# A change to a kernel

A Trainium2 kernel in Tile. Each change is traced through the code before it is run; then its result is given, and at the end why.

## The inputs

The reference program's inputs, by name, type and shape:

~~~text
L0_attn_x: float32 [2, 1024, 512]
L0_attn_Wq: float32 [512, 512]
L0_attn_bq: float32 [512]
L0_attn_Wkv: float32 [512, 128]
L0_attn_bkv: float32 [128]
L0_ffn_w1: float32 [1408, 512]
L0_ffn_w2: float32 [1408, 512]
L0_ffn_w3: float32 [512, 1408]
L1_attn_q_w: float32 [512, 512]
L1_attn_kv_w: float32 [256, 512]
L1_attn_c_w: float32 [512, 512]
L1_ffn_w_gate: float32 [512, 2048]
L1_ffn_w_up: float32 [512, 2048]
L1_ffn_w_down: float32 [2048, 512]
~~~

## The kernel

This version passes the check below. Parts that the changes do not touch are left out, as marked.

~~~python
import math
from contextlib import ExitStack
import concourse.bass as bass
import concourse.tile as tile
from concourse import mybir
from concourse.masks import make_causal_mask, make_identity
from concourse._compat import with_exitstack
F32 = mybir.dt.float32
BF16 = mybir.dt.bfloat16
F32R = mybir.dt.float32r
I32 = mybir.dt.int32
AF = mybir.ActivationFunctionType
ALU = mybir.AluOpType
AX = mybir.AxisListType
PSUM = bass.MemoryType.PSUM
P = 128
GT = 4
EPS_LN = 1e-5
@with_exitstack
def two_layer_sandwich(
    ctx: ExitStack,
    tc: tile.TileContext,
# ... lines 23 to 41 left out
):
    nc = tc.nc
    B, T, D = x.shape
    NT = B * T // P
    NG = NT // GT
    TB = T // P
    DC = D // P
    GW = GT * P
    H0 = f0_w1.shape[1]
    HC = H0 // P
    NS = f1_wd.shape[0]
    FF = NS * 4 * P
    xf = x.flatten_outer_dims().rearrange("(t p) d -> p t d", p=P)
    of = out.flatten_outer_dims().rearrange("(t p) d -> p t d", p=P)
    keep = ctx.enter_context(tc.tile_pool(name="keep", bufs=1))
    ps = ctx.enter_context(tc.tile_pool(name="ps", bufs=4, space=PSUM))
    n_o, n_ring = [0], [0]
    def ps_a(name):
        return ps.tile([P, 512], F32, tag="a", name=name)
    def ps_v(name):
        return ps.tile([P, 512], F32, tag="v", name=name, bufs=1)
    def ps_o(name):
        n_o[0] += 1
        if n_o[0] % 4 == 0:
            return ps_v(name)
        return ps.tile([P, 512], F32, tag="o", name=name, bufs=3)
    def ring(name, dtype=F32, shape=(P, 512)):
        n_ring[0] += 1
        if (n_ring[0] - 1) % 7 % 2:
            return ps.tile(list(shape), dtype, tag="o", name=name, bufs=3)
        return ps.tile(list(shape), dtype, tag="a", name=name)
    def ring8(name):
        n_ring[0] += 1
        k = (n_ring[0] - 1) % 8
        if k == 7:
            return ps_v(name)
        if k % 2:
            return ps.tile([P, 512], F32, tag="o", name=name, bufs=3)
        return ps_a(name)
    bank = [ps_a]
    ident = keep.tile([P, P], F32, tag="ident", name="ident")
    make_identity(nc, ident)
    ones = keep.tile([P, P], F32, tag="ones", name="ones")
    nc.gpsimd.memset(ones, 1.0)
    eps_t = keep.tile([P, 1], F32, tag="eps", name="eps_t")
    nc.gpsimd.memset(eps_t, EPS_LN)
    warm = keep.tile([P, 1], F32, tag="warm", name="warm")
    nc.scalar.activation(warm, eps_t, AF.Sqrt)
    x_sb = keep.tile([P, NT, D], F32, tag="x", name="x_sb")
    aw_stack, l0_stack, p0_stack = ExitStack(), ExitStack(), ExitStack()
    p0 = p0_stack.enter_context(tc.tile_pool(name="p0", bufs=1, side="right"))
    w0 = l0_stack.enter_context(tc.tile_pool(name="w0", bufs=1))
    s0 = l0_stack.enter_context(tc.tile_pool(name="s0", bufs=2))
    wq0 = p0.tile([P, DC, D], F32, tag="wq0", name="wq0")
    nc.scalar.dma_start(out=wq0, in_=a0_wq.rearrange("(c p) f -> p c f", p=P))
    wkv0 = p0.tile([P, DC, P], F32, tag="wkv0", name="wkv0")
    nc.scalar.dma_start(out=wkv0, in_=a0_wkv.rearrange("(c p) f -> p c f", p=P))
    w1 = w0.tile([P, DC, H0], F32R, tag="w1", name="w1")
    w2 = w0.tile([P, DC, H0], F32R, tag="w2", name="w2")
    w3 = w0.tile([P, HC, D], F32R, tag="w3", name="w3")
    def big(name, dtype):
        return s0.tile([P, DC * H0], dtype, tag="raw", name=name)
    def load_x(t0, t1):
        for t in range(t0, t1):
            nc.sync.dma_start(out=x_sb[:, t, :], in_=xf[:, t, :])
    def load_w(src, name):
        raw = big(f"raw_{name}", F32)
        s = src.rearrange("(c p) f -> p c f", p=P)
        n, f = s.shape[1:]
        for c in range(0, n, max(1, n // DC)):
            e = min(n, c + max(1, n // DC))
            nc.sync.dma_start(
                out=raw[:, c * f : e * f].rearrange("p (c f) -> p c f", f=f), in_=s[:, c:e, :]
            )
        return raw
    load_x(0, GT)
    bias = p0.tile([64, D + P], F32R, tag="bias", name="bias")
    ones_r = p0.tile([64, P], F32R, tag="ones_r", name="ones_r")
    braw = s0.tile([P, 2 * GW], F32, tag="hl", name="braw", bufs=4)[:64, : D + P]
    bhi = s0.tile([P, 2 * GW], F32R, tag="hl", name="bhi", bufs=4)[:64, : D + P]
# ... lines 122 to 133 left out
    def ln_stats(pool, srcs, name, roots=True):
        n = len(srcs)
        st = pool.tile([P, n, 6], F32, tag=f"st{n}", name=f"st_{name}")
        mv = pool.tile([P, n, 2], F32, tag=f"mv{n}", name=f"mv_{name}", bufs=4)
        rs = pool.tile([P, n], F32, tag=f"rs{n}", name=f"rs_{name}", bufs=4)
# ... lines 139 to 146 left out
    def inverse_root(pool, mv, n, name, rs=None):
        if rs is None:
            rs = pool.tile([P, n], F32, tag=f"rs{n}", name=f"rs_{name}", bufs=4)
        v = pool.tile([P, 2, n], F32, tag=f"nv{n}", name=f"nv_{name}", bufs=1)
        y = pool.tile([P, n], I32, tag=f"ny{n}", name=f"ny_{name}", bufs=1)
# ... lines 152 to 155 left out
        for _ in range(3):
# ... lines 157 to 160 left out
    def ln_apply(dst, src, mv, rs, k):
        nc.vector.tensor_scalar(
            dst, src, mv[:, k, 0:1], rs[:, k : k + 1], ALU.subtract, ALU.mult
        )
    def minus_mean(pool, mv, rs, n):
        nb = pool.tile([P, n], F32, tag=f"nb{n}", name=f"nb{n}", bufs=4)
        nc.vector.scalar_tensor_tensor(nb, mv[:, :, 0], -1.0, rs, ALU.mult, ALU.mult)
        return nb
    def transpose4(src, pt):
        for c in range(4):
            nc.tensor.transpose(pt[:, c * P : (c + 1) * P], src[:, c * P : (c + 1) * P], ident)
    def ln_residual(pool, src, t, name):
        mv, rs = ln_stats(pool, [src], name)
        tmp = pool.tile([P, D], F32, tag="tmp", name=f"tmp_{name}")
        ln_apply(tmp, src, mv, rs, 0)
        nc.gpsimd.tensor_tensor(x_sb[:, t, :], x_sb[:, t, :], tmp, ALU.add)
    NGRP, HPG, HD = 4, 8, 16
    NA = NGRP * HPG
    full = [P, NGRP, HPG, HD]
    ln0, scs, kvs = {}, {}, {}
    def l0_stats(g, ks=range(GT)):
        srcs = [x_sb[:, GT * g + k, :] for k in ks]
        mv, rs = ln_stats(s0, srcs, f"a0_{g}_{ks[0]}")
        for n, k in enumerate(ks):
            ln0[GT * g + k] = (mv, rs, n)
    xTs = {}
    def l0_pre(t):
        xn = s0.tile([P, D], F32, tag="xn", name=f"xna_{t}")
        ln_apply(xn, x_sb[:, t, :], *ln0.pop(t))
        pt = ps_o(f"pt_a0_{t}")
        transpose4(xn, pt)
        xTs[t] = p0.tile([P, DC, P], F32, tag="xT", name=f"xT_{t}", bufs=2)
        nc.scalar.copy(xTs[t].rearrange("p c t -> p (c t)"), pt)
    def l0_post(t):
# ... lines 195 to 200 left out
        kv = p0.tile([P, NGRP, 2, HD], F32, tag="kv", name=f"kv_{t}", bufs=NT - GT)
        nc.scalar.copy(kv.rearrange("p g s d -> p (g s d)"), pkv[:, :P])
        qk = p0.tile([P, NGRP, HPG, HD], F32, tag="qk", name=f"qk_{t}", bufs=2)
# ... lines 204 to 208 left out
        if k == 0:
            scs[g] = p0.tile([P, GT * NA, 1], F32, tag="sc", name=f"sc_{g}", bufs=NG)
# ... lines 211 to 215 left out
    def l0_softmax(g):
        sc = scs.pop(g)
        mx = p0.tile([P, GT * NA], F32, tag="mx", name=f"mx_{g}", bufs=1)
        nc.vector.tensor_reduce(mx, sc, AX.X, ALU.max)
        at = p0.tile([P, GT * NA, 1], F32, tag="at", name=f"at_{g}", bufs=1)
        nc.vector.tensor_tensor(at, sc, mx.unsqueeze(2), ALU.subtract)
        nc.scalar.activation(at, at, AF.Exp, scale=1.0 / math.sqrt(HD))
        sm = p0.tile([P, GT * NA], F32, tag="mx", name=f"sm_{g}", bufs=1)
        nc.vector.tensor_reduce(sm, at, AX.X, ALU.add)
        nc.vector.reciprocal(sm, sm)
        nc.vector.tensor_tensor(at, at, sm.unsqueeze(2), ALU.mult)
        return at
    def l0_values(g, at):
        x = Half()
        x.ao = []
        for k in range(GT):
            ao = p0.tile([P, D], F32, tag="ao", name=f"ao_{g}_{k}", bufs=GT)
# ... lines 233 to 242 left out
    def l0_add(g, x):
        for k in range(GT):
            ln_apply(x.ao[k], x.ao[k], x.mv, x.rs, k)
            xt = x_sb[:, GT * g + k, :]
            nc.gpsimd.tensor_tensor(xt, xt, x.ao[k], ALU.add)
    class Half:
        pass
    NQC = H0
    def junk_tile(name):
        return s0.tile([P, 2, GW], F32, tag="hl", name=name, bufs=4).rearrange("p s t -> p (s t)").bitcast(BF16)
    def quant_sums(raw, name):
        part = s0.tile([P, DC], F32, tag="part", name=f"part_{name}")
        for c in range(DC):
            nc.scalar.activation(
                junk_tile(f"abs_{name}_{c}")[:, :NQC], raw[:, c * NQC : (c + 1) * NQC], AF.Abs,
                accum_out=part[:, c : c + 1],
            )
        return part
    def quant_limits(part, name, pt):
        nc.tensor.matmul(pt[:, :DC], ones, part, start=True, stop=True)
        tot = s0.tile([P, 1], F32, tag="tot", name=f"tot_{name}")
        nc.vector.tensor_reduce(tot, pt[:, :DC], AX.X, ALU.add)
        th = s0.tile([P, 2], F32, tag="th", name=f"th_{name}", bufs=3)
        half = 0.5 / (P * DC * NQC)
        nc.vector.tensor_scalar(th[:, 0:1], tot, half, 0.5e-8, ALU.mult, ALU.add)
        nc.vector.tensor_scalar(th[:, 1:2], th[:, 0:1], -1.0, None, ALU.mult)
        return th
    def quant_apply(wt, raw, th, c):
        w = raw[:, c * NQC : (c + 1) * NQC]
        neg = junk_tile(f"neg_{c}")[:, :NQC]
        nc.vector.tensor_scalar(neg, w, th[:, 1:2], None, ALU.is_lt)
        nc.vector.scalar_tensor_tensor(
            wt.rearrange("p c f -> p (c f)")[:, c * NQC : (c + 1) * NQC],
            w, th[:, 0:1], neg, ALU.is_gt, ALU.subtract,
        )
    def l0_xT_stats(g):
        x = Half()
        x.g = g
        x.mv, x.rs = ln_stats(s0, [x_sb[:, GT * g + k, :] for k in range(GT)], f"f0_{g}")
        x.T = big(f"xTg_{g}", F32R)[:, : 2 * DC * GW].rearrange("p (s c t) -> p s c t", s=2, c=DC)
        x.n = {}
        return x
    def l0_xT_norm(x, k):
        x.n[k] = s0.tile([P, D], F32, tag="xn", name=f"xnf_{x.g}_{k}")
        ln_apply(x.n[k], x_sb[:, GT * x.g + k, :], x.mv, x.rs, k)
    def l0_xT(x, ks, pts):
        for k, pt in zip(ks, pts):
            transpose4(x.n.pop(k), pt)
        for k, pt in zip(ks, pts):
            src = pt.rearrange("p (c t) -> p c t", c=DC)
            cols = slice(k * P, (k + 1) * P)
            nc.scalar.copy(x.T[:, 0, :, cols], src)
            nc.vector.tensor_tensor(
                x.T[:, 1, :, cols], src, x.T[:, 0, :, cols].bitcast(F32), ALU.subtract
            )
    def l0_hidden(g, hc, xT):
# ... lines 299 to 307 left out
        h = s0.tile([P, GW], F32, tag="h", name=f"h0_{g}_{hc}")
        nc.scalar.activation(h, p1, AF.Sigmoid)
        nc.vector.tensor_tensor(h, h, p2, ALU.mult)
        hl = s0.tile([P, 2, GW], F32R, tag="hl", name=f"hl0_{g}_{hc}", bufs=4)
# ... lines 312 to 315 left out
    def l0_out(g, hc, hl):
# ... lines 317 to 324 left out
        if hc == HC - 1:
            po = pos0.pop(g)
            last = g == NG - 1
            pool = aw if last else s0
            mv, rs = ln_stats(pool, po, f"f0o_{g}")
            if last:
                nb = minus_mean(aw, mv, rs, GT)
            for k in range(GT):
                tmp = pool.tile([P, D], F32, tag="xn", name=f"tmp_{g}_{k}", bufs=2)
                if last and k % 2:
                    nc.scalar.activation(
                        tmp, po[k], AF.Identity, scale=rs[:, k : k + 1], bias=nb[:, k : k + 1]
                    )
                else:
                    ln_apply(tmp, po[k], mv, rs, k)
                xt = x_sb[:, GT * g + k, :]
                nc.gpsimd.tensor_tensor(xt, xt, tmp, ALU.add)
    NU = FF // (2 * P)
    HW = GW // 2
    dw = ctx.enter_context(tc.tile_pool(name="dw", bufs=2 * NU, space=bass.MemoryType.DRAM))
    kept, kept_down, pieces = {}, {}, []
    def left_piece(pool, tag, bufs, n, i):
        w = pool.tile([P, 8, 2, P], F32, tag=tag, name=f"wl_{n}_{i}", bufs=bufs)
        nc.sync.dma_start(
            out=w[:, 0:4].rearrange("p b c m -> p (b c m)"), in_=(f1_wg, f1_wu)[i][n]
        )
        kept[n, i] = dw.tile([P, 4, 2, P], F32, tag="kept", name=f"kept_{n}_{i}")
        a11, a12, a22, a21, s1_, s2_, s4_ = (w[:, k] for k in range(7))
        return kept[n, i], w, (
            (s1_, a21, a22, ALU.add), (s2_, s1_, a11, ALU.subtract),
            (a21, a11, a21, ALU.subtract), (s4_, a12, s2_, ALU.subtract),
        )
    def right_piece(pool, tag, bufs, S, j):
        w = pool.tile([P, 8, HW], F32, tag=tag, name=f"wr_{S}_{j}", bufs=bufs)
        nc.sync.dma_start(
            out=w[:, 0:4], in_=f1_wd[S].rearrange("p (b j d) -> p b j d", b=4, j=2)[:, :, j, :]
        )
        if j == 0:
            kept_down[S] = dw.tile([P, 4, 2, HW], F32, tag="keptd", name=f"keptd_{S}", bufs=NS)
        b11, b21, b22, b12, t1, t2, t4 = (w[:, k] for k in range(7))
        return kept_down[S][:, :, j, :], w, (
            (t1, b12, b11, ALU.subtract), (t2, b22, t1, ALU.subtract),
            (b12, b22, b12, ALU.subtract), (t4, b21, t2, ALU.subtract),
        )
# ... lines 369 to 371 left out
    def begin_piece(pool, tag, bufs):
        f, a, b = pieces.pop(0)
        begun.append(f(pool, tag, bufs, a, b))
    def end_piece(k=None):
        if begun:
            to, w, ops = begun[0]
            for op in ops if k is None else ops[k : k + 1]:
                nc.gpsimd.tensor_tensor(*op)
            if k is None or k == 3:
                nc.gpsimd.dma_start(out=to, in_=w[:, 3:7])
                begun.pop(0)
    NH, NKV, DK = 16, 4, 32
    REP = NH // NKV
    QK = D + NKV * DK
    NQ = T // GW
    dq = ctx.enter_context(
        tc.tile_pool(name="dq", bufs=B * NQ, space=bass.MemoryType.DRAM)
    )
    def transposed(src, pt, n=4):
        for c in range(n):
            nc.tensor.transpose(pt[:, c * P : (c + 1) * P], src[:, c * P : (c + 1) * P], ident)
# ... lines 393 to 396 left out
    def a1_start(b):
        st = Batch()
        st.b = b
        st.d, st.k, st.v = {}, {}, {}
        st.ln = {}
        st.oT = {}
        return st
    done = {}
    batches = {}
    def batch(b):
        if b not in batches:
            batches[b] = a1_start(b)
        return batches[b]
    def a1_stats(st, G):
        tiles = [x_sb[:, st.b * TB + G * GT + k, :] for k in range(GT)]
        mv, rs = ln_stats(aw, tiles, f"a1_{st.b}_{G}", roots=False)
        st.ln[G] = mv, rs, minus_mean(aw, mv, rs, GT)
    waiting_adds = []
    hold_adds = [False]
    def soon(f):
        if hold_adds[0]:
            waiting_adds.append(f)
        else:
            f()
    def flush():
        while waiting_adds:
            waiting_adds.pop(0)()
    def project_parts(st, i, on_act=False):
        nm = f"{st.b}_{i}"
        h = Task()
        G, ig = divmod(i, GT)
        cols = slice(ig * P, (ig + 1) * P)
        def first():
            if ig == 0:
                st.d[G] = dq.tile([2, P, NKV + 1, GW], F32, tag="dq", name=f"dq_{nm}")
                pool = aw if st.b == 0 else s1
                st.v[G] = pool.tile([P, GT, NKV * DK], F32, tag="v", name=f"v_{nm}", bufs=NQ)
                if G not in st.ln:
                    a1_stats(st, G)
            mv, rs, nb = st.ln[G]
            xn = aw.tile([P, D], F32, tag="xn", name=f"xn1_{nm}", bufs=2)
            if on_act:
                nc.scalar.activation(
                    xn, x_sb[:, st.b * TB + i, :], AF.Identity, scale=rs[:, ig : ig + 1],
                    bias=nb[:, ig : ig + 1],
                )
            else:
                ln_apply(xn, x_sb[:, st.b * TB + i, :], mv, rs, ig)
            pt = bank[0](f"pxt_{nm}")
            transposed(xn, pt)
            h.xT = aw.tile([P, DC, P], F32, tag="xT", name=f"xT1_{nm}", bufs=2)
            nc.scalar.copy(h.xT.rearrange("p c t -> p (c t)"), pt)
        def second():
# ... lines 450 to 455 left out
            for c in range(DC):
# ... lines 457 to 459 left out
                )
            nc.scalar.copy(st.v[G][:, ig, :], pkv[:, NKV * DK : 2 * NKV * DK])
            h.ra = aw.tile([P, NH + NKV, DK], F32, tag="ra", name=f"ra_{nm}", bufs=2)
            rbs = [
                aw.tile([P, NKV, DK], F32, tag="rbk", name=f"rbk_{nm}"),
                aw.tile([P, D], F32, tag="xn", name=f"rbq_{nm}", bufs=2)
                .rearrange("p (h f) -> p h f", f=DK),
            ]
            for h0, n, ps_qk, ct, sit, rb_h in (
                (NH, NKV, pkv, cos_t, sin_t, rbs[0]), (0, NH, pq, cosq_t, sinq_t, rbs[1])
            ):
                src = ps_qk[:, : n * DK].rearrange("p (h f) -> p h f", f=DK)
# ... lines 472 to 482 left out
        def third():
# ... lines 484 to 488 left out
            hi, lo = [
                aw.tile([P, NKV + 1, P], F32R, tag=f"hl{n}", name=f"hl{n}_{nm}") for n in range(2)
            ]
            for pt, c0, c1 in ((pk, NKV, NKV + 1), (pq, 0, NKV)):
                src = pt[:, : (c1 - c0) * P].rearrange("p (c t) -> p c t", t=P)
                nc.scalar.copy(hi[:, c0:c1, :], src)
# ... lines 495 to 500 left out
    with tc.manual_schedule(engines={mybir.EngineType.PE, mybir.EngineType.Pool}):
# ... lines 502 to 528 left out
        at = l0_softmax(0)
# ... lines 530 to 536 left out
        l0_pre(10)
        l0_stats(3)
        l0_post(9)
        l0_pre(11)
        quant_apply(w2, raw2, th2, 0)
        l0_post(10)
        xs = l0_xT_stats(0)
        l0_pre(12)
        quant_apply(w2, raw2, th2, 1)
        l0_post(11)
        l0_pre(13)
        quant_apply(w2, raw2, th2, 2)
        l0_post(12)
        l0_pre(14)
        quant_apply(w2, raw2, th2, 3)
        part3 = quant_sums(raw3, "w3")
        l0_post(13)
        l0_pre(15)
        l0_xT_norm(xs, 0)
        l0_xT_norm(xs, 1)
        l0_post(14)
        l0_xT(xs, (0, 1), [ps_o(f"pt_f0_{k}") for k in (0, 1)])
        l0_xT_norm(xs, 2)
        l0_xT_norm(xs, 3)
        th3 = quant_limits(part3, "w3", ps_o("psum_w3"))
        l0_post(15)
        l0_xT(xs, (2, 3), [ps_o(f"pt_f0_{k}") for k in (2, 3)])
        pend = []
        def outs(n):
            for _ in range(n):
                l0_out(*pend.pop(0))
        for g in range(NG):
            nxt = None
            for hc in range(HC):
                pend.append((g, hc, l0_hidden(g, hc, xs.T)))
                if g == 0 and hc == 0:
                    for c in range(DC):
                        quant_apply(w3, raw3, th3, c)
                if g == NG - 1 and hc == HC - 1:
                    parts[GT][1]()
                    parts[GT + 1][0]()
                    parts[GT + 1][1]()
                    parts[GT + 2][0]()
                if hc == HC - 1:
                    outs(2)
                elif hc != 2 and (g > 0 or hc > 2):
                    outs(1)
                if g + 1 < NG:
                    if hc == 2:
                        at = l0_softmax(g + 1)
                        ao = l0_values(g + 1, at)
                    if hc == 3:
                        l0_add(g + 1, ao)
                    if hc == 4:
                        nxt = l0_xT_stats(g + 1)
                    if hc in (6, 7):
                        for k in (0, 1):
                            l0_xT_norm(nxt, 2 * (hc - 6) + k)
                    if hc in (7, 8):
                        ks = (2 * (hc - 7), 2 * (hc - 7) + 1)
                        l0_xT(nxt, ks, [ps_a(f"pt_f{g + 1}_{k}") for k in ks])
                else:
                    if hc == 0:
                        for G in range(NQ):
                            a1_stats(batch(0), G)
                        parts = [project_parts(batch(0), i, on_act=i > GT + 1) for i in range(TB)]
                    if 1 <= hc <= 2 * GT:
                        if hc % 2:
                            parts[hc // 2][0]()
                            if hc > 1:
                                parts[hc // 2 - 1][2]()
                        else:
                            parts[hc // 2 - 1][1]()
                    elif hc == 2 * GT + 1:
                        parts[GT - 1][2]()
                        done[0] = GT
                        parts[GT][0]()
                step = HC * g + hc
                if step <= HC * (NG - 2) + 3:
                    if step % 3 == 2:
                        end_piece()
                    elif step % 3 == 0 and step < HC * (NG - 2) + 2:
                        begin_piece(p0, "wq0", 1)
                if g == NG - 2 and hc == 4:
                    p0_stack.close()
                    aw = aw_stack.enter_context(tc.tile_pool(name="aw", bufs=1, side="right"))
                    wq1 = aw.tile([P, DC, D], F32, tag="wq1", name="wq1")
                    wkv1 = aw.tile([P, DC, 256], F32, tag="wkv1", name="wkv1")
                    nc.sync.dma_start(out=wq1, in_=a1_wq.rearrange("(c p) f -> p c f", p=P))
                    nc.sync.dma_start(out=wkv1, in_=a1_wkv.rearrange("(c p) f -> p c f", p=P))
                    cos_t = aw.tile([P, TB, 32], F32, tag="cos", name="cos_t")
                    sin_t = aw.tile([P, TB, 32], F32, tag="sin", name="sin_t")
                    nc.sync.dma_start(out=cos_t, in_=rope_cos.rearrange("(t p) f -> p t f", p=P))
                    nc.sync.dma_start(out=sin_t, in_=rope_sin.rearrange("(t p) f -> p t f", p=P))
                    cosq_t = aw.tile([P, TB, 32], F32, tag="cosq", name="cosq_t")
                    sinq_t = aw.tile([P, TB, 32], F32, tag="sinq", name="sinq_t")
                    nc.sync.dma_start(out=cosq_t, in_=ropeq_cos.rearrange("(t p) f -> p t f", p=P))
                    nc.sync.dma_start(out=sinq_t, in_=ropeq_sin.rearrange("(t p) f -> p t f", p=P))
            xs = nxt
        outs(len(pend))
    l0_stack.close()
    at_stack = ExitStack()
    wc_pool = at_stack.enter_context(tc.tile_pool(name="wc", bufs=1))
    s1 = at_stack.enter_context(tc.tile_pool(name="s1", bufs=2))
    wc1 = wc_pool.tile([P, DC, D], F32, tag="wc1", name="wc1")
    nc.sync.dma_start(out=wc1, in_=a1_wc.rearrange("(c p) f -> p c f", p=P))
    identb = wc_pool.tile([P, P], BF16, tag="identb", name="identb")
    nc.vector.tensor_copy(identb, ident)
    cmaskb = wc_pool.tile([P, P], BF16, tag="cmaskb", name="cmaskb")
    cmask = s1.tile([P, D], F32, tag="xn", name="cmask", bufs=1)[:, :P]
    make_causal_mask(nc, cmask, mask_val=-3.0e38)
    nc.vector.tensor_copy(cmaskb, cmask)
    onesb = wc_pool.tile([P, P], BF16, tag="onesb", name="onesb")
    nc.gpsimd.memset(onesb, 1.0)
    pms = []
    for k in range(2):
        pm = wc_pool.tile([P, GT, REP, DK], BF16, tag=f"pm{k}", name=f"pm{k}")
        nc.gpsimd.memset(pm, 0.0)
        pms.append(pm)
    n_pm = 0
    def in_pieces(m, name):
        nonlocal n_pm
        pm = pms[n_pm % 2]
        n_pm += 1
        r1 = s1.tile([P, GT, REP], F32, tag="r1", name=f"r1_{name}")
        nc.vector.tensor_copy(pm[:, :, :, 0], m)
        nc.vector.tensor_tensor(r1, m, pm[:, :, :, 0], ALU.subtract)
        nc.vector.tensor_copy(pm[:, :, :, 1], r1)
        nc.vector.tensor_tensor(pm[:, :, :, 2], r1, pm[:, :, :, 1], ALU.subtract)
        return pm
    def pieces_T(pm, name):
        pt = ring(f"pmt_{name}", BF16, (P, GT, P))
        for ii in range(GT):
            nc.tensor.transpose(pt[:, ii, :], pm[:, ii, :, :].rearrange("p r f -> p (r f)"), identb)
        mT = s1.tile([P, GW], BF16, tag="mT", name=f"mT_{name}")
        nc.scalar.copy(mT, pt.rearrange("p i t -> p (i t)"))
        return mT
    def load_q(tk):
        tk.q = s1.tile([P, REP, GW], F32, tag="q4", name=f"q4_{tk.nm}", bufs=4)
        src = tk.st.d[tk.Q][:, :, tk.g, :].rearrange("s (r d) t -> s d r t", r=REP)
        for blk in range(4):
            nc.sync.dma_start(out=tk.q[blk * DK : (blk + 1) * DK], in_=src[blk % 2])
    def load_k(st, G):
        st.k[G] = s1.tile([P, NKV, GW], F32, tag="k4", name=f"k4_{st.b}_{G}", bufs=3)
        src = st.d[G][:, :, NKV, :].rearrange("s (g d) t -> s d g t", g=NKV)
        for blk in range(4):
            nc.sync.dma_start(out=st.k[G][blk * DK : (blk + 1) * DK], in_=src[blk // 2])
    def score_step(tk, ii, ch, heads):
        st, g, i = tk.st, tk.g, GT * tk.Q + ii
        k0 = ch * GW
        k1 = min(k0 + GW, (i + 1) * P)
        w = k1 - k0
        for r in heads:
            pa = ring(f"psc_{tk.nm}_{ii}_{ch}_{r}")
            nc.tensor.matmul(
                pa[:, :w], tk.q.bitcast(F32R)[:, r, ii * P : (ii + 1) * P],
                st.k[ch].bitcast(F32R)[:, g, :w],
                start=True, stop=True,
            )
            if k1 == (i + 1) * P:
                nc.tensor.matmul(
                    pa[:, w - P : w], identb, cmaskb, start=False, stop=True,
                    skip_group_check=True,
                )
            mx = tk.mx[:, ii, r, ch : ch + 1]
            nc.vector.tensor_reduce(mx, pa[:, :w], AX.X, ALU.max, negate=True)
            junk = s1.tile(
                [P, GW], BF16, tag="junk", name=f"junk_{tk.nm}_{ii}_{ch}_{r}", bufs=3
            )
            nc.scalar.activation(
                junk[:, :w], pa[:, :w], AF.Exp, bias=mx, accum_out=tk.sm[:, ii, r, ch : ch + 1]
            )
    LN2, R2 = math.log(2.0), math.sqrt(2.0)
    def minus_log(v, m, name):
        def tmp(tag, dtype=F32):
            return s1.tile([P, GT, REP], dtype, tag=tag, name=f"{tag}_{name}", bufs=1)
        vi = v.bitcast(I32)
        e, f = tmp("lge", I32), tmp("lgf", I32)
        ef, z, z2, p = tmp("lgw"), tmp("lgz"), tmp("lgy"), tmp("lgp")
        nc.vector.tensor_scalar(e, vi, 23, None, ALU.logical_shift_right)
        nc.vector.tensor_scalar(
            f, vi, 0x7FFFFF, 0x3F800000, ALU.bitwise_and, ALU.bitwise_or
        )
        fr = f.bitcast(F32)
        nc.vector.tensor_scalar(ef, e, -LN2, 126.5 * LN2, ALU.mult, ALU.add)
        nc.vector.tensor_scalar(z, fr, R2, None, ALU.add)
        nc.vector.reciprocal(z, z)
        nc.vector.scalar_tensor_tensor(z, fr, R2, z, ALU.subtract, ALU.mult)
        nc.vector.tensor_tensor(z2, z, z, ALU.mult)
        nc.vector.tensor_scalar(p, z2, 1.0 / 9.0, 1.0 / 7.0, ALU.mult, ALU.add)
        nc.vector.tensor_tensor(p, p, z2, ALU.mult)
        nc.vector.scalar_tensor_tensor(p, p, 1.0 / 5.0, z2, ALU.add, ALU.mult)
        nc.vector.scalar_tensor_tensor(p, p, 1.0 / 3.0, z2, ALU.add, ALU.mult)
        nc.vector.scalar_tensor_tensor(p, p, 1.0, z, ALU.add, ALU.mult)
        nc.vector.scalar_tensor_tensor(ef, p, -2.0, ef, ALU.mult, ALU.add)
        nc.vector.tensor_tensor(ef, ef, m, ALU.add)
        return ef
    def shifts(tk):
        m, sm = tk.mx[:, :, :, 0], tk.sm[:, :, :, 0]
        if tk.Q > 0:
            n = tk.Q + 1
            m = s1.tile([P, GT, REP], F32, tag="mfin", name=f"mfin_{tk.nm}")
            nc.vector.tensor_reduce(m, tk.mx[:, :, :, :n], AX.X, ALU.min)
            d = s1.tile([P, GT, REP, n], F32, tag="md", name=f"md_{tk.nm}")
            nc.vector.tensor_tensor(
                d, m.unsqueeze(3).to_broadcast([P, GT, REP, n]), tk.mx[:, :, :, :n], ALU.subtract
            )
            nc.scalar.activation(d, d, AF.Exp)
            nc.vector.tensor_tensor(d, d, tk.sm[:, :, :, :n], ALU.mult)
            sm = s1.tile([P, GT, REP], F32, tag="sfin", name=f"sfin_{tk.nm}")
            nc.vector.tensor_reduce(sm, d, AX.X, ALU.add)
        tk.pm = in_pieces(minus_log(sm, m, tk.nm), tk.nm)
    def maxima_T(tk):
        tk.mT = pieces_T(tk.pm, tk.nm)
    def prob_step(tk, j):
        st, g = tk.st, tk.g
        jj = j - GT * tk.Q
        c0 = max(jj, 0) * P
        pas = [ring(f"pst_{tk.nm}_{j}_{r}") for r in range(REP)]
        for r in range(REP):
            nc.tensor.matmul(
                pas[r][:, c0:],
                st.k[j // GT].bitcast(F32R)[:, g, (j % GT) * P : (j % GT + 1) * P],
                tk.q.bitcast(F32R)[:, r, c0:], start=True, stop=False,
            )
        for r in range(REP):
            rows = slice(DK * r, DK * r + DK)
            nc.tensor.matmul(
                pas[r][:, c0:], onesb[rows, :], tk.mT[rows, c0:], start=False, stop=True
            )
        for pr in range(2):
            p = s1.tile([P, 2, GW], F32, tag="pT", name=f"pT_{tk.nm}_{j}_{pr}", bufs=4)
            for e in range(2):
                nc.scalar.activation(p[:, e, c0:], pas[2 * pr + e][:, c0:], AF.Exp)
            if jj >= 0:
                nc.gpsimd.affine_select(
                    out=p[:, :, c0 : c0 + P], in_=p[:, :, c0 : c0 + P],
                    compare_op=ALU.is_ge, fill=0.0, base=0,
                    pattern=[[0, 2], [1, P]], channel_multiplier=-1,
                )
            tk.pT[j, pr] = p
    def value_step(tk, j):
        st, g = tk.st, tk.g
        c0 = max(j - GT * tk.Q, 0) * P
        last = GT * tk.Q + GT - 1
        if j == 0:
            tk.po = ps_v(f"po_{tk.nm}")
        for r in range(REP):
            nc.tensor.matmul(
                tk.po[DK * r : DK * r + DK, c0:], st.v[j // GT][:, j % GT, g * DK : (g + 1) * DK],
                tk.pT[j, r // 2][:, r % 2, c0:], start=(j == 0), stop=(j == last),
            )
        del tk.pT[j, 0], tk.pT[j, 1]
        if j == last:
            if g == 0:
                st.oT[tk.Q] = s1.tile([P, NKV, GW], F32, tag="oT", name=f"oT_{tk.nm}", bufs=1)
            nc.vector.tensor_copy(st.oT[tk.Q][:, g, :], tk.po)
    def output_parts(st, Q):
        def part(ii):
            nm = f"{st.b}_{Q}_{ii}"
            py = ring(f"py_{nm}")
            for c in range(DC):
                nc.tensor.matmul(
                    py, st.oT[Q][:, c, ii * P : (ii + 1) * P], wc1[:, c, :],
                    start=(c == 0), stop=(c == DC - 1),
                )
            mv, rs = ln_stats(s1, [py], f"y_{nm}", roots=False)
            xt = x_sb[:, st.b * TB + GT * Q + ii, :]
            tmp = s1.tile([P, D], F32, tag="xn", name=f"tmpy_{nm}", bufs=1)
            ln_apply(tmp, py, mv, rs, 0)
            soon(lambda: nc.gpsimd.tensor_tensor(xt, xt, tmp, ALU.add))
        return [lambda ii=ii: part(ii) for ii in range(GT)]
    tw = aw_stack.enter_context(tc.tile_pool(name="tw", bufs=1, side="right"))
    tasks = []
    for b in range(B):
        for Q in range(NQ):
            for g in range(NKV):
                tk = Task()
                tk.b, tk.Q, tk.g, tk.n, tk.nm = b, Q, g, len(tasks), f"{b}_{Q}_{g}"
                tk.pT = {}
                tasks.append(tk)
    due = {}
    def later(step, parts, apart=1):
        for k, f in enumerate(parts):
            due.setdefault(step + k * apart, []).append(f)
    w1a = None
    derived = {}
    def load_unit(n):
        derived[n] = []
        for i, src in enumerate((f1_wg, f1_wu)):
            pool = w1b if n % 3 == 2 else w1a
            w = pool.tile(
                [P, 7, 2, P], F32, tag="w7", name=f"w7_{n}_{i}", bufs=2 if n % 3 == 2 else 4
            )
            nc.sync.dma_start(
                out=w[:, 0:3].rearrange("p b c m -> p (b c m)"), in_=src[n % NU][:, : 6 * P]
            )
            nc.sync.dma_start(out=w[:, 3:7], in_=kept[n % NU, i])
            derived[n].append([w[:, k] for k in range(7)])
    def sides(xT, xd):
        b11, b12 = xT[:, 0:2, :HW], xT[:, 0:2, HW:]
        b21, b22 = xT[:, 2:4, :HW], xT[:, 2:4, HW:]
        nc.vector.tensor_tensor(xd[:, 0], b12, b11, ALU.subtract)
        nc.vector.tensor_tensor(xd[:, 1], b22, xd[:, 0], ALU.subtract)
        nc.vector.tensor_tensor(b12, b22, b12, ALU.subtract)
        nc.vector.tensor_tensor(xd[:, 2], b21, xd[:, 1], ALU.subtract)
        return (b11, b21, b22, xd[:, 0], xd[:, 1], b12, xd[:, 2])
    loaded = [0]
    def finish(b, i):
        done[b] = i + 1
    def load_upto(n):
        while loaded[0] < min(n, len(tasks)):
            tk = tasks[loaded[0]]
            tk.st = batch(tk.b)
            if done.get(tk.b, 0) < GT * (tk.Q + 1):
                return
            if tk.g == 0:
                load_k(tk.st, tk.Q)
            load_q(tk)
            loaded[0] += 1
    with tc.manual_schedule(engines={mybir.EngineType.PE, mybir.EngineType.Pool}):
        s_steps = [
            (tk, ii, ch)
            for tk in tasks for ii in range(GT) for ch in range(tk.Q + 1)
        ]
        t_steps = [(tk, j) for tk in tasks for j in range(GT * tk.Q + GT)]
        first, s_end, n = {}, {}, 0
        for tk in tasks:
            first[tk.n] = n
            n += GT * (tk.Q + 1)
            s_end[tk.n] = n
        pos = 0
        def scores_up_to(n, step, between=lambda: None):
            nonlocal pos
            while pos < min(n, len(s_steps)):
                tk, ii, ch = s_steps[pos]
                if ii == 0 and ch == 0:
                    load_upto(tk.n + 2)
                    assert loaded[0] > tk.n
                    tk.mx = s1.tile([P, GT, REP, NQ], F32, tag="mxs", name=f"mxs_{tk.nm}", bufs=3)
                    tk.sm = s1.tile([P, GT, REP, NQ], F32, tag="sms", name=f"sms_{tk.nm}", bufs=3)
                score_step(tk, ii, ch, range(0, 2))
                between()
                score_step(tk, ii, ch, range(2, REP))
                pos += 1
                if pos == s_end[tk.n]:
                    shifts(tk)
                    later(first[tk.n] - 1, [lambda tk=tk: maxima_T(tk)])
        RATE = 4.0 / 3.0
        def wanted(step):
            return max(
                math.ceil(
                    s_end[tk.n]
                    - RATE * max(0, first[tk.n] - min(5, 3 + tk.n // 2) - step)
                )
                for tk in tasks
            )
        load_upto(2)
        parts[GT][2]()
        finish(0, GT)
        parts[GT + 2][1]()
        parts[GT + 1][2]()
        finish(0, GT + 1)
        bank[0] = ring
        parts[GT + 3][0]()
        scores_up_to(1, -2)
        parts[GT + 3][1]()
        parts[GT + 2][2]()
        finish(0, GT + 2)
        scores_up_to(2, -2)
        parts[GT + 3][2]()
        finish(0, GT + 3)
        scores_up_to(s_end[0], -2)
        scores_up_to(wanted(-1), -1)
        for f in due.pop(-1):
            f()
        n1 = first[NQ * NKV]
        begins = [(1, i, 1+2*i) for i in range(TB)]
        for b, i, at in begins:
            hold = []
            def begin(b=b, i=i, hold=hold):
                hold.extend(project_parts(batch(b), i))
                hold[0]()
            def end(b=b, i=i, hold=hold):
                hold[2]()
                finish(b, i)
            later(at, [begin, lambda hold=hold: hold[1](), flush, end])
        for k in range(len(pieces)):
            later(2 + 4 * k, [lambda: begin_piece(tw, "w8", 2)])
            for i in range(4):
                later(4 + 4 * k + i, [lambda i=i: end_piece(i)])
        assert 4 * len(pieces) + 8 <= len(t_steps) - 3 * GT * NQ
        f1_first = Task()
        def f1_begin():
            nonlocal w1a
            aw_stack.close()
            w1a = ctx.enter_context(tc.tile_pool(name="w1a", bufs=1, side="right"))
            load_unit(0)
            load_unit(1)
            f1_first.xT = w1a.tile([P, DC, GW], F32, tag="xT", name="xTg1_0")
            f1_first.xd = w1a.tile([P, 3, 2, HW], F32, tag="xd", name="xdg1_0")
            f1_first.mv, f1_first.rs = ln_stats(s1, [x_sb[:, k, :] for k in range(GT)], "f1_0", roots=False)
        def f1_tile(k):
            xn = s1.tile([P, D], F32, tag="xn", name=f"xnf1_{k}", bufs=1)
            ln_apply(xn, x_sb[:, k, :], f1_first.mv, f1_first.rs, k)
            pt = ring(f"ptf1_{k}")
            transposed(xn, pt)
            nc.scalar.copy(
                f1_first.xT[:, :, k * P : (k + 1) * P],
                pt.rearrange("p (c t) -> p c t", c=DC),
            )
            if k == GT - 1:
                f1_first.B = sides(f1_first.xT, f1_first.xd)
        later(len(t_steps) - 3 * GT * NQ, [f1_begin])
        for k in range(GT):
            later(len(t_steps) - GT * NQ + k, [lambda k=k: f1_tile(k)])
        prev = []
        def values(step):
            if len(prev) < 2 and step < len(t_steps):
                return
            ptk, pj = prev.pop(0)
            value_step(ptk, pj)
            if pj == GT * ptk.Q + GT - 1 and ptk.g == NKV - 1:
                later(step + 1, output_parts(ptk.st, ptk.Q))
        for step, (tk, j) in enumerate(t_steps):
            hold_adds[0] = True
            prob_step(tk, j)
            flush()
            prev.append((tk, j))
            waiting = [lambda: values(step)]
            def between():
                while waiting:
                    waiting.pop()()
            scores_up_to(wanted(step), step, between)
            between()
            for f in due.pop(step, []):
                f()
        values(len(t_steps))
        while due:
            step = min(due)
            flush()
            for f in due.pop(step):
                f()
        flush()
    at_stack.close()
    w1b = ctx.enter_context(tc.tile_pool(name="w1b", bufs=1))
    s2 = ctx.enter_context(tc.tile_pool(name="s2", bufs=2))
    down = {}
    def load_down(g, S):
        w = w1b.tile([P, 7, 2, HW], F32, tag="wd7", name=f"wd7_{g}_{S}", bufs=2)
        nc.sync.dma_start(
            out=w[:, 0:3].rearrange("p b j d -> p (b j d)"), in_=f1_wd[S][:, : 3 * D]
        )
        nc.sync.dma_start(out=w[:, 3:7], in_=kept_down[S])
        down[g, S] = [w[:, k] for k in range(7)]
    chain, slots = [], [0]
    last = [None]
    def fill(items, n=6):
        chain.extend(items)
        slots[0] = n
    def choose(all=False):
        share = sum(w for w, _ in chain) / max(1, slots[0])
        slots[0] -= 1
        while chain and (all or share > 0.2):
            w, f = chain.pop(0)
            f()
            share -= w
    def product(p, a, b, first=False):
        for c in range(2):
            nc.tensor.matmul(
                p, a[:, c, :], b[:, c, :], start=(first and c == 0), stop=(c == 1),
                skip_group_check=not first,
            )
    def add(d, p):
        nc.vector.tensor_tensor(d, d, p, ALU.add)
    def f1_unit(u, nm, B, w, h, ab, then):
        b11, b21, b22, t1, t2, t3, t4 = B
        gate = w1a.tile([P, 2, GW], F32, tag="gate", name=f"gate_{nm}", bufs=2)
        p5 = w1a.tile([P, 2, HW], F32, tag="p5", name=f"p5_{nm}", bufs=1)
        hu = h.rearrange("p (i u) t -> p u i t", u=2)[:, u]
        au = ab.rearrange("p (i u) t -> p u i t", u=2)[:, u]
        dst = (gate, hu)
        prior = last[0]
        banks = {
            n: [ring8(f"p{n}1_{nm}_{i}")[:, :HW] for i in "gu"]
            for n in ("acb" if prior else "bca")
        }
        pa, pb, pc = banks["a"], banks["b"], banks["c"]
        for i in range(2):
            product(pb[i], w[i][0], b11, first=True)
            nc.scalar.copy(dst[i][:, 0, :HW], pb[i])
            product(pc[i], w[i][4], t1, first=True)
            nc.scalar.copy(p5[:, i, :], pc[i])
            if i == 0 and prior:
                prior.sigmoid()
        if prior:
            prior.multiply()
        choose()
        for i in range(2):
            product(pb[i], w[i][5], t2)
            nc.scalar.copy(dst[i][:, 0, HW:], pb[i])
            product(pa[i], w[i][1], b21, first=True)
            add(dst[i][:, 0, :HW], pa[i])
        if prior:
            prior.size()
        choose()
        for i in range(2):
            product(pb[i], w[i][3], t3)
            nc.scalar.copy(dst[i][:, 1, HW:], pb[i])
            product(pc[i], w[i][6], b22)
            add(dst[i][:, 0, HW:], pc[i])
            add(dst[i][:, 1, HW:], p5[:, i, :])
        choose()
        for i in range(2):
            product(pb[i], w[i][2], t4)
            nc.scalar.copy(dst[i][:, 1, :HW], pb[i])
        me = last[0] = Task()
        me.sigmoid = lambda: nc.scalar.activation(au, gate, AF.Sigmoid)
        def multiply():
            nc.vector.tensor_tensor(gate, gate, au, ALU.mult)
            nc.vector.tensor_tensor(hu, hu, gate, ALU.mult)
        def size():
            nc.scalar.activation(au, hu, AF.Abs)
            if u == 1:
                fill(then(choice(nm, h, ab)))
        me.multiply, me.size = multiply, size
    def f1_hidden(g, S, B, then):
        pool = w1a if S == 0 else s2
        h = pool.tile([P, 4, GW], F32, tag=f"h{S}", name=f"h1_{g}_{S}", bufs=1)
        ab = s2.tile([P, 4, GW], F32, tag="ab", name=f"ab_{g}_{S}", bufs=1)
        for u in range(2):
            n = NU * g + 2 * S + u
            if n + 2 < NU * NG:
                load_unit(n + 2)
            if S < 2 and u == 1:
                load_down(g, S)
            f1_unit(u, f"{g}_{S}_{u}", B, derived.pop(n), h, ab, then)
        return h
    def choice(nm, h, ab):
        ops = []
        def op2(us, *a):
            ops.append((us, lambda: nc.vector.tensor_tensor(*a)))
        g1 = s2.tile([P, 3, GW], BF16, tag="g1", name=f"g1_{nm}", bufs=1)
        g2 = s2.tile([P, 2, GW], BF16, tag="g2", name=f"g2_{nm}", bufs=1)
        g3 = s2.tile([P, GW], BF16, tag="g3", name=f"g3_{nm}", bufs=1)
        op2(1.8, g1, ab[:, 0:3, :], ab[:, 1:4, :], ALU.is_ge)
        op2(1.2, g2, ab[:, 0:2, :], ab[:, 2:4, :], ALU.is_ge)
        op2(0.7, g3, ab[:, 0, :], ab[:, 3, :], ALU.is_ge)
        sa = s2.tile([P, 2, GW], BF16, tag="sa", name=f"sa_{nm}", bufs=1)
        sb = s2.tile([P, 2, GW], BF16, tag="sb", name=f"sb_{nm}", bufs=1)
        op2(0.7, sa, g1[:, 0:2, :], g2, ALU.add)
        op2(0.7, sb, g1[:, 1:3, :], g2, ALU.add)
        op2(0.4, sa[:, 0, :], sa[:, 0, :], g3, ALU.add)
        op2(0.4, sa[:, 1, :], sa[:, 1, :], g1[:, 0, :], ALU.subtract)
        op2(0.4, sb[:, 0, :], g1[:, 2, :], sb[:, 0, :], ALU.subtract)
        op2(0.4, sb[:, 1, :], sb[:, 1, :], g3, ALU.add)
        for j, (s, lim, op) in enumerate((
            (sa[:, 0, :], 2.0, ALU.is_ge), (sa[:, 1, :], 1.0, ALU.is_ge),
            (sb[:, 0, :], 0.0, ALU.is_ge), (sb[:, 1, :], 1.0, ALU.is_le),
        )):
            ops.append((0.7, lambda j=j, s=s, lim=lim, op=op: nc.vector.scalar_tensor_tensor(
                h[:, j, :], s, lim, h[:, j, :], op, ALU.mult
            )))
        return ops
    sums = {}
    def token_sums(g, S, h):
        x = s2.tile([P, 3, 2, HW], F32, tag="hx", name=f"hx_{g}_{S}")
        a11, a12 = h[:, 0:2, :HW], h[:, 2:4, :HW]
        a21, a22 = h[:, 0:2, HW:], h[:, 2:4, HW:]
        sums[S] = (a11, a12, a22, a21, x[:, 0], x[:, 1], x[:, 2])
        return [
            (0.7, lambda a=a: nc.vector.tensor_tensor(*a)) for a in (
                (x[:, 0], a21, a22, ALU.add), (x[:, 1], x[:, 0], a11, ALU.subtract),
                (a21, a11, a21, ALU.subtract), (x[:, 2], a12, x[:, 1], ALU.subtract),
            )
        ]
    def run(items):
        for _, f in items:
            f()
    def f1_down(g, S, k, acc):
        a11, a12, a22, s3_, s1_, s2_, s4_ = sums[S]
        b11, b21, b22, t3, t1, t2, t4 = down[g, S]
        pairs = ((a11, b11), (s1_, t1), (a12, b21), (s2_, t2), (s4_, b22), (s3_, t3), (a22, t4))
        for m, (a, b) in enumerate(pairs):
            for j in range(2):
                start = S == 0 and j == 0 and m % 2 == 0
                nc.tensor.matmul(
                    acc[m // 2][:, m % 2 * HW : (m % 2 + 1) * HW],
                    a[:, j, k * P : (k + 1) * P], b[:, j, :],
                    start=start, stop=True, skip_group_check=not start,
                )
    def f1_collect(nm, acc):
        o = s2.tile([P, 2, GW], F32, tag="xo", name=f"o_{nm}")
        p15 = s2.tile([P, 2, HW], F32, tag="p15", name=f"p15_{nm}", bufs=1)
        e = s2.tile([P, 2, HW], F32, tag="e", name=f"e_{nm}", bufs=1)
        two = [P, 2, HW]
        def halves(t):
            return t.rearrange("p (i d) -> p i d", i=2)
# ... lines 1135 to 1144 left out
        def last_part():
            nc.vector.tensor_tensor(o[:, 1, :HW], acc[3][:, :HW], e[:, 1, :], ALU.add)
        return o, last_part
    def norm_items(srcs, nm, use):
        n = len(srcs)
        st = s2.tile([P, n, 6], F32, tag=f"st{n}", name=f"st_{nm}")
        mv = s2.tile([P, n, 2], F32, tag=f"mv{n}", name=f"mv_{nm}", bufs=4)
        def one(k):
            nc.vector.bn_stats(out=st[:, k, :], in_=srcs[k])
            nc.vector.bn_aggr(out=mv[:, k, :], in_=st[:, k, :])
        return [(0.9, lambda k=k: one(k)) for k in range(n)] + [
            (2.8, lambda: use(mv, inverse_root(s2, mv, n, nm)))
        ]
    def f1_store(g, k, collected, late, final):
        o, finish_o = collected
        def add_x(i, mv, rs):
            t = GT * g + k + 2 * i
            ln_apply(o[:, i, :], o[:, i, :], mv, rs, i)
            nc.gpsimd.tensor_tensor(x_sb[:, t, :], x_sb[:, t, :], o[:, i, :], ALU.add)
            nc.gpsimd.dma_start(out=of[:, t, :], in_=x_sb[:, t, :])
        def use(mv, rs):
            for i in range(2):
                add_x(i, mv, rs)
        if final:
            for i in range(2):
                t = GT * g + k + 2 * i
                mv, rs = ln_stats(s2, [o[:, i, :]], f"f1_{g}_{k}_{i}")
                if i == 0:
# ... lines 1173 to 1177 left out
                    eng, queue = nc.gpsimd, nc.gpsimd
                else:
                    ln_apply(o[:, 1, :], o[:, 1, :], mv, rs, 0)
                    eng, queue = nc.vector, nc.sync
# ... lines 1182 to 1188 left out
        elif g == NG - 1:
            use(*ln_stats(s2, [o[:, i, :] for i in range(2)], f"f1_{g}_{k}"))
        else:
            run(items)
    def f1_norm(g):
        tiles = [x_sb[:, GT * g + k, :] for k in range(GT)]
        pairs = [
            s2.tile([P, 2, D], F32, tag="xo", name=f"xnf1_{g}_{k}") for k in range(GT // 2)
# ... lines 1197 to 1199 left out
        def use(mv, rs):
            got.extend((rs, minus_mean(s2, mv, rs, GT)))
        def scale(k):
            rs, nb = got
            nc.scalar.activation(
                xns[k], tiles[k], AF.Identity, scale=rs[:, k : k + 1], bias=nb[:, k : k + 1]
            )
# ... lines 1207 to 1209 left out
    def f1_xT(g, xns):
        xT = w1a.tile([P, DC, GW], F32, tag="xT", name=f"xTg1_{g}")
        xd = w1a.tile([P, 3, 2, HW], F32, tag="xd", name=f"xdg1_{g}")
        for k in range(GT):
            pt = ring8(f"ptf1_{g}_{k}")
            transpose4(xns[k], pt)
            nc.scalar.copy(
                xT[:, :, k * P : (k + 1) * P], pt.rearrange("p (c t) -> p c t", c=DC)
            )
        return xT, xd
    B = f1_first.B
    E = mybir.EngineType
    with tc.manual_schedule(engines={E.PE, E.Activation, E.DVE, E.SP, E.Pool}):
        for g in range(NG):
# ... lines 1224 to 1226 left out
                def then(ops, S=S):
                    if S == 0:
                        return ops + token_sums(g, 0, hs[0])
                    if S == 1 and more:
                        return ops + norm
                    if S == 2 and more:
                        for k in range(GT):
                            ops.insert(3 * k + 3, scales[k])
                    return ops
# ... lines 1236 to 1247 left out
            if more:
                B = sides(xT, xd)
# ... lines 1250 to 1265 left out
):
# ... lines 1267 to 1269 left out
    def lay(a):
        return np.ascontiguousarray(a)
    def hidden_columns(w):
        w = np.asarray(w)
        d, f = w.shape
        return lay(w.reshape(d, f // 512, 128, 4).transpose(0, 1, 3, 2).reshape(d, f))
    def units(w):
        v = hidden_columns(w).reshape(2, 2, 128, 4, 2, 2, 128)
        v = v.transpose(3, 5, 2, 4, 0, 1, 6)
        b = [v[:, :, :, i, k] for i, k in ((0, 0), (0, 1), (1, 1), (1, 0))]
        return lay(np.stack(b, axis=3).reshape(8, 128, 1024))
    def down(w):
        v = np.asarray(w).reshape(4, 128, 2, 2, 2, 256)
        b = [v[:, :, i, :, k] for i, k in ((0, 0), (1, 0), (1, 1), (0, 1))]
        return lay(np.stack(b, axis=2).reshape(4, 128, 2048))
# ... lines 1285 to 1312 left out
    for name, a in ins.items():
        arrays[f"in_{name}"] = a
        args.append(
            nc.dram_tensor(f"in_{name}", a.shape, mybir.dt.from_np(a.dtype), kind="ExternalInput").ap()
        )
    shape = tuple(np.shape(L0_attn_x))
    args.append(nc.dram_tensor("out", shape, F32, kind="ExternalOutput").ap())
# ... lines 1320 to 1324 left out
~~~

## The check

Each version is built for the chip and then run in the instruction-level simulator with its race detector on. The run must end, and the outputs must be finite and agree with the reference within bounds. A version can fail by a data race, a semaphore race, a deadlock, NaN or inf, wrong values, a read of memory that it has not written, or a refusal by the build. The simulator fills memory that was never written with NaN and refuses most reads of bytes that still belong to an earlier tile. Tile gives a tile its slot at its first write; tiles of one tag take their slots in the order in which the code first writes them, while other ready work may be reordered; a deadlock over slots is found when the kernel is built.

## Change 1, to the kernel above

~~~diff
--- before.py
+++ after.py
@@ -789,7 +789,7 @@
         del tk.pT[j, 0], tk.pT[j, 1]
         if j == last:
             if g == 0:
-                st.oT[tk.Q] = s1.tile([P, NKV, GW], F32, tag="oT", name=f"oT_{tk.nm}", bufs=1)
+                st.oT[tk.Q] = s1.tile([P, NKV, GW], F32, tag="oT", name=f"oT_{tk.nm}", bufs=2)
             nc.vector.tensor_copy(st.oT[tk.Q][:, g, :], tk.po)
     def output_parts(st, Q):
         def part(ii):
@@ -809,7 +809,7 @@
     tw = aw_stack.enter_context(tc.tile_pool(name="tw", bufs=1, side="right"))
     tasks = []
     for b in range(B):
-        for Q in range(NQ):
+        for Q in range(NQ) if b == 0 else reversed(range(NQ)):
             for g in range(NKV):
                 tk = Task()
                 tk.b, tk.Q, tk.g, tk.n, tk.nm = b, Q, g, len(tasks), f"{b}_{Q}_{g}"
@@ -850,8 +850,9 @@
             tk.st = batch(tk.b)
             if done.get(tk.b, 0) < GT * (tk.Q + 1):
                 return
-            if tk.g == 0:
-                load_k(tk.st, tk.Q)
+            for G in range(tk.Q + 1):
+                if G not in tk.st.k:
+                    load_k(tk.st, G)
             load_q(tk)
             loaded[0] += 1
     with tc.manual_schedule(engines={mybir.EngineType.PE, mybir.EngineType.Pool}):
@@ -911,7 +912,7 @@
         for f in due.pop(-1):
             f()
         n1 = first[NQ * NKV]
-        begins = [(1, i, 1+2*i) for i in range(TB)]
+        begins = [(1, i, 4 + i * (n1 - 20) // TB) for i in range(TB)]
         for b, i, at in begins:
             hold = []
             def begin(b=b, i=i, hold=hold):
@@ -957,7 +958,7 @@
             ptk, pj = prev.pop(0)
             value_step(ptk, pj)
             if pj == GT * ptk.Q + GT - 1 and ptk.g == NKV - 1:
-                later(step + 1, output_parts(ptk.st, ptk.Q))
+                later(step + 1, output_parts(ptk.st, ptk.Q), 2)
         for step, (tk, j) in enumerate(t_steps):
             hold_adds[0] = True
             prob_step(tk, j)
~~~

### Trace

1. The diff, hunk by hunk.
- `value_step`: tag "oT" in `s1` goes from bufs=1 to bufs=2.
- `tasks`: for b=1 the Q order becomes 1, 0. This alters `first`, `s_end`, `s_steps` and `t_steps`.
- `load_upto`: loads every missing `st.k[G]` up to Q, tag "k4", bufs=3.
- `begins`: the steps of the b=1 projections.
- `values`: output parts two steps apart.

2. Numbers. `l0_pre(15)` is the last tile, so NT=16 and NG=4. The projections cover b=0 ahead of the loop and b=1 in `begins`, so B=2, TB=8, T=1024, NQ=2. A Q=0 task has 4 t-steps and 4 s-steps; a Q=1 task has 8 and 8. Tasks 0..3 take steps 0..15, then task 4 takes 16..23, task 5 24..31, task 6 32..39, task 7 40..47. `n1` = first[8] = 48. With the new order, tasks 8..11 are (b=1, Q=1) with 8 steps each, and tasks 12..15 are (b=1, Q=0). The total stays 96.

3. oT space. NKV*GW*4 = 8192 bytes are added per partition. Left side in bytes: `keep` about 33856; `wc` 8192+768+2048 = 11008; `s1`: xn 2048, r1 128, mT 2048, q4 32768, k4 24576, mxs and sms 768, junk 3072, log temporaries 384, mfin/md/sfin 512, pT 16384, oT 16384, v 4096, statistics about 900, giving about 104070. Together about 148930. The printed `w1a` tiles are w7 28672, xT 8192, xd 6144, gate 8192, p5 2048, h0 8192 = 61440. The sum is about 210370. The Trainium skill's SBUF page gives about 208 KiB usable, 212992 bytes. That leaves about 2.6 KB. The printed `aw` and `tw` tiles sum to roughly 57 KB, less than `w1a`; lines in `second` and `third` are left out, so that sum is not complete. On the printed lines the growth fits.

4. `begins`: 4 + i*28//8 gives 4, 7, 11, 14, 18, 21, 25, 28. Each entry runs begin, second, flush, end on four consecutive steps, so `finish(1, 7)` runs at step 31 and `done[1]` becomes 8 there. Does `assert loaded[0] > tk.n` hold for task 8, which now needs done >= 8? For task 8, `wanted` gives 56 - 4/3*(48-5-step). At step 37 this is 48, at step 38 it is 49.33, rounded up to 50. Task 7's term is capped at 48, and task 9's at step 38 is 46.67. So task 8's first score is issued at step 38, after step 31. The assertion passes. At task 7's start (step 30) `load_upto(9)` finds done = 7 and returns with loaded = 8, which exceeds 7. That is sufficient too.

5. `load_upto` at step 38: `load_upto(10)` sets `tk.st = batch(1)` and runs `for G in range(tk.Q + 1)`: G=0, then G=1. Are the sources written? `st.d[0]` and `st.d[1]` are made in `first()` when ig == 0 at i=0 and i=4; the stores sit in a left-out part of `third`, called by step 31. The names exist, and nothing is read under an unset key.

6. Slots of "k4". Tiles in order of first write: b0 G0, b0 G1, b1 G0, b1 G1. With bufs=3 the first three fill the slots. The fourth, b1 G1, needs the slot of b0 G0. Who still reads b0 G0 after step 38? `prob_step` reads `st.k[j // GT]`; for task 7 (b=0, Q=1, g=3), steps 40..43 are j=0..3 and read `st.k[0]` of batch 0. Those four steps are written after step 38. So the DMAs into b1 G1 must wait for matmuls of steps 40..43.

7. Who needs b1 G1, and when? At step 38 `scores_up_to(50, ...)` handles s_steps 48 and 49: (task 8, ii=0, ch=0) and (task 8, ii=0, ch=1). For the second, i = 4, k0 = 512, k1 = min(1024, 640) = 640, w = 128. Its matmul reads `st.k[ch].bitcast(F32R)[:, g, :w]` with ch=1, which is b1 G1. At step 39 `wanted` is ceil(50.67) = 51, and more scores follow. So the text order on TensorE is: score using b1 G1 (step 38), then `prob_step` of task 7 using b0 G0 (steps 40..43).

8. Could the probability matmuls be moved ahead of that score? The block is `tc.manual_schedule(engines={PE, Pool})`, naming PE as manually ordered. Independently of that name, the score writes a `ring` tile in PSUM tag "a" or "o" (4 and 3 slots), and the pas tiles of step 40 come from the same `ring` tags. Tiles of one tag are first written in code order, so a step-40 tile in the tag the score used cannot be written before the score's tile. Each call to `prob_step` takes four consecutive ring tiles, which cover both tags. The four heads of the score likewise take both. The order therefore cannot be turned round.

9. The cycle: the score (8, 0, ch 1) waits for the DMA into b1 G1; the DMA waits for the release of b0 G0; the release waits for task 7's `prob_step` at j=0..3; these stand behind the score. No schedule opens it. In the earlier order, the fourth tile b1 G1 was asked for only at the start of task 11, whose scores come after step 43, so the three slots sufficed there.

10. Remaining places. "q4" has 4 slots: tasks 8 and 9 take those of tasks 4 and 5, whose last reads are at steps 23 and 31, before step 38; closed. "v" for b=1 has NQ=2 slots in `s1` for G0 and G1, never a third tile. "oT" with two slots covers parts stretched to two-step spacing: Q0's parts at 18..24 finish long before the third oT tile. `f1_begin` at step 72 closes `aw_stack` well after the last projection at 31. The output parts after step 95 are drained by `while due`.

11. Weighing. The slot cycle over "k4" is certain on every schedule and is met while the build allocates slots. The space sum is tight but fits on the printed tiles, so a refusal is the lesser possibility. Forecast: a deadlock found at the build, the fourth k4 tile waiting for task 7's probability steps.

Verdict before the run: it deadlocks (chance of passing: 4 in 100).

### Result

The version deadlocked.

~~~text
DeadlockException: Deadlock detected!
Tile k4_1_1_6087 (needed by I-6088, InstDMACopy from kernel.py::683) is waiting for a slot of tag 'k4' of pool 's1' (bufs=3); all of that tag's slots are held by k4_0_0_3006, k4_0_1_3612, k4_1_0_6082.
Tile wr_1_0_6367 (needed by I-6368, InstDMACopy from kernel.py::359) is waiting for a slot of tag 'w8' of pool 'tw' (bufs=2); all of that tag's slots are held by wr_0_0_5928, wr_0_1_6153.
Tile q4_1_1_2_6521 (needed by I-6522, InstDMACopy from kernel.py::678) is waiting for a slot of tag 'q4' of pool 's1' (bufs=4); all of that tag's slots are held by q4_0_1_2_4424, q4_0_1_3_5079, q4_1_1_0_6092, q4_1_1_1_6097.
If the tiles on a line above must be live at the same time, raise bufs= for their tag or give some of them another tag.
  line 1321, in kernel: with tile.TileContext(nc) as tc:
~~~

## Trying a fix

Step 9 names the cycle: k4_1_1 waits while k4_0_0, k4_0_1, k4_1_0 hold all three slots. Four are live together. A fourth place costs 8192 bytes, beyond step 3's margin; the equal-sized second oT slot stands idle from step 24 until step 84, so k4_1_1 can borrow it.

~~~diff
--- before.py
+++ after.py
@@ -678,5 +678,6 @@
             nc.sync.dma_start(out=tk.q[blk * DK : (blk + 1) * DK], in_=src[blk % 2])
     def load_k(st, G):
-        st.k[G] = s1.tile([P, NKV, GW], F32, tag="k4", name=f"k4_{st.b}_{G}", bufs=3)
+        tag, bufs = ("oT", 2) if (st.b, G) == (B - 1, NQ - 1) else ("k4", 3)
+        st.k[G] = s1.tile([P, NKV, GW], F32, tag=tag, name=f"k4_{st.b}_{G}", bufs=bufs)
         src = st.d[G][:, :, NKV, :].rearrange("s (g d) t -> s d g t", g=NKV)
         for blk in range(4):
~~~

In tag oT the first writes come at steps 4, 24, 38 (k4_1_1), 56 and 84. Their needed slots are last read at 23 for k4_1_1, 55 for the third oT tile, and 79 for the fourth, each ahead of the request on TensorE. The w8 and q4 waits should clear with the cycle. No space is added, but the change's own total of about 210370 bytes was never confirmed; that and the left-out lines are the remaining risk. Chance of passing: 84 in 100.

The patched version passed the check.

The run confirms that lending `k4_1_1` an `oT` slot clears the build; the patched version was not run on a chip. The patch cures the fault for the check and keeps every hunk of the change. It gives up the spare `oT` slot from step 38 to step 79, so the `oT` tile of step 56 must wait for the output part of step 55. The byte total and each hunk alone remain unproven.

## Why change 1 failed

The rule that decides is that a tile whose tag has all its slots held waits until one of them is released after its holder's last read: `k4_0_0`, `k4_0_1` and `k4_1_0` hold all three, so `k4_1_1` must wait, and the first slot that could be released is that of `k4_0_0`. TensorE is ordered by hand, and the score that reads `k4_1_1` stands before the last reads of `k4_0_0`, so neither wait can end. Before the change, ascending Q for b=1 protected the three slots: the fourth `k4` tile was asked for only at the start of task 11, after the last read of the first.

On a chip. The build stops while the instructions are being ordered, so no program exists and nothing reaches a chip.

The trace in hindsight. Steps 6 to 9 decided it, and they hold.

One number is false. Step 10 says "Q0's parts at 18..24". `values` runs one step late, so task 3's last value step is taken at step 16, and `later(step + 1, ..., 2)` puts the parts at 17, 19, 21 and 23. The conclusion about the oT slots does not depend on it.

Step 3 rests partly on left-out lines, and step 5 on the stores in `third`. The pass of the patched version, which adds no bytes, shows that the space suffices and that the stores cause no fault; it does not confirm step 3's exact total. No second fault showed.

To carry over. When a change moves the first use of a tile earlier on an ordered engine, count the tiles of its tag first written no later than that tile, itself included, whose last reads on that engine come at or after that use. They must not outnumber the slots.
